# A change to a kernel

A Trainium2 kernel in raw Bass. Each change is traced through the code before it is run; then its result is given, and at the end why.

## The inputs

The reference program's inputs, by name, type and shape:

~~~text
x: float32 [8, 256, 512]
ctx_2048: float32 [8, 256, 512]
L0_xattn_time_decay: float32 [512]
L0_xattn_time_first: float32 [512]
L0_ffn_gate_w: float32 [8, 512]
L0_ffn_w1: float32 [8, 512, 2048]
L0_ffn_b1: float32 [8, 2048]
L0_ffn_w2: float32 [8, 2048, 512]
L0_ffn_b2: float32 [8, 512]
~~~

## The kernel

This version passes the check below. Parts that the changes do not touch are left out, as marked.

~~~python
from contextlib import ExitStack
import concourse.bass as bass
from concourse import mybir
P = 128
F32 = mybir.dt.float32
F16 = mybir.dt.float16
BF16 = mybir.dt.bfloat16
I32 = mybir.dt.int32
U32 = mybir.dt.uint32
ALU = mybir.AluOpType
ACT = mybir.ActivationFunctionType
AX_X = mybir.AxisListType.X
AX_XY = mybir.AxisListType.XY
LN_EPS = 1e-5
LAG_STATES = 1
LAG_INVERSE = 2
LAG_RATIO = 3
LAG_TURN_Y = 6
LAG_RESIDUAL = 7
# ... lines 20 to 25 stand in the diff
        eng.wait_ge(sem, value)
def wkv_moe_kernel(nc, x, ctx_in, time_decay, time_first, gate_w, w1, b1, w2, b2, out):
    B, T, C = x.shape
    E, _, DFF = w1.shape
    TOPK = 2
    N = B * T
    TILES = N // P
    CT = C // P
    GB = 4
    GT = GB * P
    NG = TILES // GB
    RB = GT // T
    SEG = T + 1
    FC = 512
    FT = FC // P
# ... lines 41 to 46 stand in the diff
    out_v = out.rearrange("b t c -> (b t) c").rearrange("(n p) c -> p n c", p=P)
    with ExitStack() as ctx:
        def sb(name, shape, dt):
            return ctx.enter_context(nc.sbuf_tensor(name, shape, dt))
        def sem(name):
            return ctx.enter_context(nc.semaphore(name))
        xa = sb("xa", [P, TILES, C], F32)
        xh = sb("xh", [P, CT, N], F16)
        xl = sb("xl", [P, CT, N], F16)
        stage1 = sb("stage1", [P, CT, FC], F32)
        stage2 = sb("stage2", [P, FT, C], F32)
        ident = sb("ident", [P, P], F32)
        ones = sb("ones", [P, P], F32)
        rows = sb("rows", [P, P], F32)
        b1rows = sb("b1rows", [P, P], F32)
        gate_rows = sb("gate_rows", [E, C], F32)
# ... lines 63 to 70 stand in the diff
        b1T = sb("b1T", [P, E, DFF // P], F32)
        gT = sb("gT", [P, CT, E], F32)
        gres = sb("gres", [P, 2, CT, E], F32)
# ... lines 74 to 84 left out
        logits = sb("logits", [P, TILES, E], F32)
        tot = sb("tot", [P, E], F32)
        top = sb("top", [P, 8], F32)
        topi = sb("topi", [P, 8], U32)
        topf = sb("topf", [P, 8], F32)
        iota = sb("iota", [P, E], F32)
        pick = sb("pick", [P, TOPK, E], F32)
        lsel = sb("lsel", [P, TOPK, TILES], F32)
        lmax = sb("lmax", [P, TILES], F32)
        lexp = sb("lexp", [P, TOPK, TILES], F32)
# ... lines 95 to 113 stand in the diff
        TP = CT * RB * SEG
# ... lines 115 to 129 stand in the diff
        WS = CT * FC
        w1h = yb[:, 0:2 * WS].rearrange("p (a k f) -> p a k f", a=2, k=CT)
        w1l = yb[:, 2 * WS:4 * WS].rearrange("p (a k f) -> p a k f", a=2, k=CT)
        w2h = yb[:, 4 * WS:6 * WS].rearrange("p (a k f) -> p a k f", a=2, k=FT)
        w2l = yb[:, 6 * WS:8 * WS].rearrange("p (a k f) -> p a k f", a=2, k=FT)
        vb = arena_v[:, :].bitcast(F16)
        HS = NB * FT * GT
        hh = vb[:, 0:HS].rearrange("p (n k t) -> p n k t", n=NB, k=FT)
        hl = vb[:, HS:2 * HS].rearrange("p (n k t) -> p n k t", n=NB, k=FT)
        g32 = arena_t[:, 0:FT * GT].rearrange("p (k t) -> p k t", k=FT)
        b2b = arena_t[:, TU:TU + TOPK * C].rearrange("p (k c) -> p k c", k=TOPK)
        bt = arena_t[:, TU + TOPK * C:TU + 2 * TOPK * C].rearrange("p (k c) -> p k c", k=TOPK)
        ps = ctx.enter_context(nc.psum_tensor("ps", [P, 8, 512], F32))
        psK = [ps[:, 0, :], ps[:, 1, :]]
        psV = [ps[:, 2, :], ps[:, 3, :]]
        psY = ps[:, 4, :]
        psX = [ps[:, 5, :], ps[:, 6, :]]
# ... lines 147 to 158 stand in the diff
        d_out = sem("d_out")
        c_pool = sem("c_pool")
        c_id = sem("c_id")
        c_cols = sem("c_cols")
        c_rowsT = sem("c_rowsT")
# ... lines 164 to 169 stand in the diff
        bn_done = sem("bn_done")
        mv_ready = sem("mv_ready")
        lnv_done = sem("lnv_done")
        rstd_ready = sem("rstd_ready")
        nmr_ready = sem("nmr_ready")
# ... lines 175 to 183 stand in the diff
        num_done = sem("num_done")
        den_done = sem("den_done")
        lnd_done = sem("lnd_done")
        r_ready = sem("r_ready")
        y_done = sem("y_done")
# ... lines 189 to 201 left out
        rt = sem("rt")
        top_ready = sem("top_ready")
        l_ready = sem("l_ready")
        lexp_ready = sem("lexp_ready")
        rw_ready = sem("rw_ready")
        rwd_ready = sem("rwd_ready")
# ... lines 208 to 214 stand in the diff
        w2h_ready = sem("w2h_ready")
        w2l_ready = sem("w2l_ready")
        up_mm = sem("up_mm")
        g_ready = sem("g_ready")
        hh_ready = sem("hh_ready")
        hl_ready = sem("hl_ready")
        down_mm = sem("down_mm")
# ... lines 222 to 225 left out
        STEPS = TILES + LAG_LOGIT
# ... lines 227 to 233 stand in the diff
                    if more:
                        early(c + par + 1, 1 - par)
                    up(c + par, par, 1)
                    down(c + par, par, 0)
                    if more:
                        prepare(c + par + 1, 1 - par)
                    if eng is pe_engine:
                        with eng.Fori(1, NB - 1) as n:
                            up(c + par, par, n + 1)
                            down(c + par, par, n)
                    else:
                        for n in range(1, NB - 1):
                            up(c + par, par, n + 1)
                            down(c + par, par, n)
# ... lines 248 to 256 stand in the diff
        @block.sync
        def _(sp):
            for t in range(GB):
                sp.dma_start(xa[:, t, :], x_v[:, t, :]).then_inc(d_x0[t], 16)
            for g in range(NG):
                if g >= 1:
# ... lines 263 to 281 stand in the diff
                load_chunk(0, j, j)
            with sp.Fori(0, CPE) as j:
                load_chunk(1, j, j + CPE)
            with sp.Fori(0, TILES) as t:
                sp.wait_ge(acc_done, t + NCH * TILES + 1)
# ... lines 287 to 289 left out
        def _(pool):
# ... lines 291 to 294 left out
            nc.gpsimd.memset(ones[:, :], 1.0).then_inc(c_pool, 1)
# ... lines 296 to 298 left out
            nc.gpsimd.memset(mask[:, :].rearrange("p (b n) -> p b n", n=SEG)[:, :, 0:2], 0.0).then_inc(c_pool, 1)
# ... lines 300 to 322 stand in the diff
                nc.gpsimd.tensor_scalar(x2n[:, t % 2, :], xa[:, t, :], nm[:, t:t + 1], rs2[:, t:t + 1],
                                        ALU.add, ALU.mult).then_inc(x2n_ready, 1)
            for s in range(STEPS):
                if at(s, LAG_RATIO) is not None:
                    ratio(at(s, LAG_RATIO))
# ... lines 328 to 335 stand in the diff
                    nc.gpsimd.tensor_tensor(bt[:, k, :], b2b[:, k, :], rw[:, k, bass.ds(t, 1)].broadcast_to([P, C]),
                                            ALU.mult).then_inc(b2_step, 1)
                pool.wait_ge(b2_step, t * 3 + 2)
                nc.gpsimd.tensor_tensor(bt[:, 0, :], bt[:, 0, :], bt[:, 1, :], ALU.add).then_inc(b2_step, 1)
# ... lines 340 to 344 left out
        def _(act):
# ... lines 346 to 358 left out
            def first_norm(t):
                g, j = divmod(t, GB)
                act.wait_ge(nmr_ready, g + 1)
                nc.scalar.activation(kn[:, g, j, :], xa[:, t, :], ACT.Identity,
                                     scale=rstd[:, t:t + 1], bias=nmr[:, t:t + 1]).then_inc(kn_ready, 1)
            def keys(u):
# ... lines 365 to 374 stand in the diff
                    wait(act, sq_done, t)
                    nc.scalar.activation(junk, xa[:, t, :], ACT.Square,
                                         bias=nm[:, t:t + 1], accum_out=ssq[:, t:t + 1]).then_inc(sq_done, 1)
# ... lines 378 to 399 left out
            act.wait_ge(c_cols, 1)
# ... lines 401 to 407 stand in the diff
                if at(s, LAG_SPLIT) is not None:
                    high(at(s, LAG_SPLIT))
                variance_and_inverse(at(s, LAG_RESIDUAL), at(s, LAG_INVERSE))
                g, j = s // GB + 1, s % GB
                if g < NG:
                    if j == 0:
                        first_rstd(g)
# ... lines 415 to 446 stand in the diff
                j = t % GB
                wait(dve, mv_ready, t - GB + 1)
# ... lines 449 to 452 left out
            def minus_mean(g):
                dve.wait_ge(rstd_ready, g + 1)
                nc.vector.scalar_tensor_tensor(nmr[:, g * GB:(g + 1) * GB], mv[:, g * GB:(g + 1) * GB, 0], -1.0,
# ... lines 456 to 474 stand in the diff
                                               accum_out=sm[:, t:t + 1]).then_inc(x1_ready, 1)
                dve.wait_ge(x1_ready, t + 1)
                nc.vector.tensor_scalar(nm[:, t:t + 1], sm[:, t:t + 1], -1.0 / C, None, ALU.mult).then_inc(nm_ready, 1)
# ... lines 478 to 491 left out
            dve.wait_ge(c_rowsT, 1)
# ... lines 493 to 505 stand in the diff
                nc.vector.tensor_copy(b1T[:, :, :].rearrange("p e f -> p (e f)"), psM[:, 128:256]).then_inc(c_ready, 1)
# ... lines 507 to 540 left out
            def link(ins):
                step[0] += 1
                ins.then_inc(rt, 1)
                dve.wait_ge(rt, step[0])
# ... lines 545 to 547 left out
            link(nc.vector.max(top[:, :], tot[:, :]))
            nc.vector.max_index(topi[:, :], top[:, :], tot[:, :]).then_inc(top_ready, 1)
# ... lines 550 to 635 stand in the diff
                    dve.wait_ge(down_mm, (c + 1) * TILES + tile + 1)
                    dve.wait_ge(b2_done, tile + 1)
                    dve.wait_ge(acc_done, c * TILES + tile + 1)
                    xt = xa[:, bass.ds(tile, 1), :].rearrange("p a c -> p (a c)")
# ... lines 640 to 648 stand in the diff
            pe.wait_ge(d_rows, 32)
# ... lines 650 to 657 left out
            def turn_k(u):
# ... lines 659 to 662 left out
                for t in range(GB):
                    last = nc.tensor.transpose(psK[j % 2][:, t * P:(t + 1) * P], kn[:, g, t, j * P:(j + 1) * P],
                                               ident[:, :])
                last.then_inc(kT_ready, 1)
            def turn_v(u):
# ... lines 668 to 674 stand in the diff
                last.then_inc(vT_ready, 1)
# ... lines 676 to 715 left out
            pe.wait_ge(lg_done, TILES)
            nc.tensor.matmul(psM[:, 128:128 + TILES * E], ones[:, :], logits[:, :, :].rearrange("p t e -> p (t e)"),
                             start=True, stop=True).then_inc(tot_mm, 1)
# ... lines 719 to 741 stand in the diff
                pe.wait_ge(hl_ready, c * (NB * FT) + n * FT + FT)
                for t in range(GB):
                    pe.wait_ge(acc_done, (c + 1) * TILES + n * GB + t - 1)
                    for f in range(FT):
                        hid_h = hh[:, bass.ds(n, 1), f, t * P:(t + 1) * P].rearrange("p a t -> p (a t)")
                        hid_l = hl[:, bass.ds(n, 1), f, t * P:(t + 1) * P].rearrange("p a t -> p (a t)")
                        nc.tensor.matmul(psB[t % 2], hid_h, w2h[:, par, f, :], start=(f == 0), stop=False)
                        nc.tensor.matmul(psB[t % 2], hid_h, w2l[:, par, f, :], start=False, stop=False)
# ... lines 750 to 756 stand in the diff
def kernel(**inputs):
# ... lines 758 to 763 left out
    for name in _INS:
        a = _np.ascontiguousarray(inputs[name])
        arrays[f"in_{name}_dram"] = a
        args.append(nc.dram_tensor(f"in_{name}_dram", a.shape, _mybir.dt.from_np(a.dtype), kind="ExternalInput").ap())
    for i, (shape, dtype) in enumerate(_OUTS):
        dt = _mybir.dt.from_np(_np.dtype(dtype))
        args.append(nc.dram_tensor(f"out_{i}_dram", shape, dt, kind="ExternalOutput").ap())
# ... lines 771 to 773 left out
~~~

## The check

Each version is built for the chip and then run in the instruction-level simulator with its race detector on. The run must end, and the outputs must be finite and agree with the reference within bounds. A version can fail by a data race, a semaphore race, a deadlock, NaN or inf, wrong values, a read of memory that it has not written, or a refusal by the build. The simulator fills memory that was never written with NaN and refuses most reads of bytes that still belong to an earlier tile.

## Change 1, to the kernel above

~~~diff
--- before.py
+++ after.py
@@ -20,6 +20,7 @@
 LAG_NORM = 8
 LAG_SPLIT = 9
 LAG_LOGIT = 10
+U_MAX = 80.0
 X_SCALE = 1024.0
 def wait(eng, sem, value):
     if not (isinstance(value, int) and value <= 0):
@@ -41,6 +42,7 @@
     CPE = DFF // FC
     NCH = TOPK * CPE
     NB = N // GT
+    HID, W2, NS = FT, FT + 1, FT + 2
     assert NB == 4 and FT == 4 and CT == 4 and GB == 4 and C == 512 and NCH % 2 == 0
     x_v = x.rearrange("b t c -> (b t) c").rearrange("(n p) c -> p n c", p=P)
     v_v = ctx_in.rearrange("b t c -> (b t) c").rearrange("(n p) c -> p n c", p=P)
@@ -63,8 +65,10 @@
         cols = sb("cols", [P, 2 * CT], F32)
         edec = sb("edec", [P, CT], F32)
         dcol = sb("dcol", [P, CT], F32)
-        um = sb("um", [P, CT], F32)
-        nup = sb("nup", [P, CT], F32)
+        bonus = sb("bonus", [P, CT], F32)
+        half = sb("half", [P, CT], F32)
+        minus_half = sb("minus_half", [P, CT], F32)
+        ebonus = sb("ebonus", [P, CT], F32)
         mask = sb("mask", [P, RB * SEG], F32)
         decay = sb("decay", [P, CT, RB * SEG], F32)
         eps = sb("eps", [P, 1], F32)
@@ -95,19 +99,18 @@
         lsum = sb("lsum", [P, TILES], F32)
         linv = sb("linv", [P, TILES], F32)
         rw = sb("rw", [P, TOPK, TILES], F32)
-        ptmp = sb("ptmp", [P, TILES, E], F32)
-        b1tmp = sb("b1tmp", [P, DFF // P, E], F32)
+        ptmp = sb("ptmp", [P, TOPK, TILES, E], F32)
+        b1tmp = sb("b1tmp", [P, TOPK, DFF // P, E], F32)
         b1c = sb("b1c", [P, TOPK, DFF // P], F32)
         mb = sb("mb", [P, TOPK], F32)
         mb2 = sb("mb2", [P, NCH], F32)
-        mx = sb("mx", [P, NCH, 2], F32)
-        q = sb("q", [P, NCH, 3], F32)
-        eb = sb("eb", [P, 2, 3], I32)
-        eh = sb("eh", [P, 2, 3], I32)
-        ei = sb("ei", [P, 2, 3], I32)
-        scale = sb("scale", [P, 2, 3], F32)
-        descale = sb("descale", [P, 2, 3], F32)
-        gsc = sb("gsc", [P, 2], F32)
+        mx = sb("mx", [P, NCH, NS], F32)
+        q = sb("q", [P, NCH, NS], F32)
+        mq = sb("mq", [P, NCH], F32)
+        eb = sb("eb", [P, 2, NS], I32)
+        scale = sb("scale", [P, 2, NS], F32)
+        descale = sb("descale", [P, 2, NS], F32)
+        gsc = sb("gsc", [P, 2, FT], F32)
         bias = sb("bias", [P, 2, FT], F32)
         rwc = sb("rwc", [P, NCH, TILES], F32)
         rwd = sb("rwd", [P, 2, TILES], F32)
@@ -115,15 +118,13 @@
         TU = CT * GT
         arena_y = sb("arena_y", [P, NG * TU], F32)
         arena_v = sb("arena_v", [P, NG * TU], F32)
-        arena_t = sb("arena_t", [P, 2 * TU + 2 * TP], F32)
+        arena_t = sb("arena_t", [P, TU + 3 * TP], F32)
         arena_s = sb("arena_s", [P, 3 * C], F32)
         kn = arena_y[:, :].rearrange("p (g t c) -> p g t c", g=NG, t=GB)
         yT = arena_y[:, :].rearrange("p (g k n) -> p g k n", g=NG, k=CT)
         vn = arena_v[:, :].rearrange("p (n c) -> p n c", c=C)
         ek = arena_t[:, 0:TU].rearrange("p (k n) -> p k n", k=CT)
-        ekv = arena_t[:, TU:2 * TU].rearrange("p (k n) -> p k n", k=CT)
-        s1 = arena_t[:, 2 * TU:2 * TU + TP].rearrange("p (k n) -> p k n", k=CT)
-        sv = arena_t[:, 2 * TU + TP:2 * TU + 2 * TP].rearrange("p (k n) -> p k n", k=CT)
+        s1, eav, sv = [arena_t[:, TU + i * TP:TU + (i + 1) * TP].rearrange("p (k n) -> p k n", k=CT) for i in range(3)]
         x2n = arena_s[:, 0:2 * C].rearrange("p (a c) -> p a c", a=2)
         junk = arena_s[:, 2 * C:3 * C]
         yb = arena_y[:, :].bitcast(F16)
@@ -147,12 +148,13 @@
         psM = ps[:, 7, :]
         psA = [ps[:, n, :] for n in range(FT)]
         psB = [ps[:, 4, :], ps[:, 5, :]]
-        psS = ps[:, 6, 0:3]
+        psS = ps[:, 6, 0:NS]
         d_x0 = [sem(f"d_x0_{t}") for t in range(GB)]
         d_x = [sem(f"d_x{g}") for g in range(1, NG)]
         d_v = [sem(f"d_v{g}") for g in range(NG)]
         d_rows = sem("d_rows")
         d_gate = sem("d_gate")
+        d_w1f = [sem(f"d_w1f{f}") for f in range(FT)]
         d_w1 = sem("d_w1")
         d_w2 = sem("d_w2")
         d_b2 = sem("d_b2")
@@ -164,6 +166,7 @@
         c_edec = sem("c_edec")
         c_dcol = sem("c_dcol")
         c_dve = sem("c_dve")
+        c_bonus = sem("c_bonus")
         c_gateT = sem("c_gateT")
         c_g3 = sem("c_g3")
         c_ready = sem("c_ready")
@@ -175,9 +178,8 @@
         kn_ready = sem("kn_ready")
         kT_ready = sem("kT_ready")
         vT_ready = sem("vT_ready")
-        ek_ready = sem("ek_ready")
+        k1_ready = sem("k1_ready")
         keys_ready = sem("keys_ready")
-        sv_in = sem("sv_in")
         v_used = sem("v_used")
         sv_ready = sem("sv_ready")
         s1_ready = sem("s1_ready")
@@ -208,7 +210,10 @@
         mx_done = sem("mx_done")
         q_ready = sem("q_ready")
         sum_ready = sem("sum_ready")
-        sc_step = sem("sc_step")
+        eb_ready = sem("eb_ready")
+        de_ready = sem("de_ready")
+        gsc_ready = sem("gsc_ready")
+        bias_ready = sem("bias_ready")
         sc_ready = sem("sc_ready")
         w1h_ready = sem("w1h_ready")
         w1l_ready = sem("w1l_ready")
@@ -227,7 +232,7 @@
         def at(s, lag):
             return s - lag if 0 <= s - lag < TILES else None
         pe_engine = nc.tensor
-        def walk_chunks(eng, up, down, early, prepare):
+        def walk_chunks(eng, up, down, early, prepare, start):
             def pair(c, last):
                 for par in range(2):
                     more = not (last and par == 1)
@@ -248,9 +253,7 @@
                     if more:
                         up(c + par + 1, 1 - par, 0)
                     down(c + par, par, NB - 1)
-            early(0, 0)
-            prepare(0, 0)
-            up(0, 0, 0)
+            start()
             with eng.Fori(0, NCH // 2 - 1) as i:
                 pair(2 * i, False)
             pair(NCH - 2, True)
@@ -263,19 +266,24 @@
                     sp.dma_start(xa[:, g * GB:(g + 1) * GB, :], x_v[:, g * GB:(g + 1) * GB, :]).then_inc(d_x[g - 1], 16)
                 sp.dma_start(vn[:, g * GB:(g + 1) * GB, :], v_v[:, g * GB:(g + 1) * GB, :]).then_inc(d_v[g], 16)
             sp.wait_ge(top_ready, 1)
-            picked = [sp.value_load(topi[0:1, k:k + 1], min_val=0, max_val=E - 1) for k in range(TOPK)]
+            picked = [sp.value_load(topi[0:1, 0:1], min_val=0, max_val=E - 1)]
+            def w1_part(k, j):
+                return w1[bass.ds(picked[k], 1), :, bass.ds(j * FC, FC)].rearrange("e (k p) f -> p (e k) f", p=P)
+            def w2_part(k, j):
+                return w2[bass.ds(picked[k], 1), bass.ds(j * FC, FC), :].rearrange("e (k p) d -> p (e k) d", p=P)
             def load_chunk(k, j, c):
-                wait(sp, w1h_ready, c)
-                wait(sp, w1l_ready, c)
-                sp.dma_start(stage1[:, :, :],
-                             w1[bass.ds(picked[k], 1), :, bass.ds(j * FC, FC)]
-                             .rearrange("e (k p) f -> p (e k) f", p=P)).then_inc(d_w1, 16)
-                wait(sp, w2h_ready, c)
-                wait(sp, w2l_ready, c)
-                sp.dma_start(stage2[:, :, :],
-                             w2[bass.ds(picked[k], 1), bass.ds(j * FC, FC), :]
-                             .rearrange("e (k p) d -> p (e k) d", p=P)).then_inc(d_w2, 16)
-            load_chunk(0, 0, 0)
+                sp.wait_ge(w1h_ready, c * FT)
+                sp.wait_ge(w1l_ready, c * FT)
+                sp.dma_start(stage1[:, :, :], w1_part(k, j)).then_inc(d_w1, 16)
+                sp.wait_ge(w2h_ready, c)
+                sp.wait_ge(w2l_ready, c)
+                sp.dma_start(stage2[:, :, :], w2_part(k, j)).then_inc(d_w2, 16)
+            for f in range(FT):
+                sp.dma_start(stage1[:, :, f * P:(f + 1) * P],
+                             w1[bass.ds(picked[0], 1), :, f * P:(f + 1) * P]
+                             .rearrange("e (k p) f -> p (e k) f", p=P)).then_inc(d_w1f[f], 16)
+            sp.dma_start(stage2[:, :, :], w2_part(0, 0)).then_inc(d_w2, 16)
+            picked.append(sp.value_load(topi[0:1, 1:2], min_val=0, max_val=E - 1))
             for k in range(TOPK):
                 sp.dma_start(b2b[:, k, :], b2[bass.ds(picked[k], 1), :].broadcast_to([P, C])).then_inc(d_b2, 16)
             with sp.Fori(1, CPE) as j:
@@ -300,23 +308,23 @@
             nc.gpsimd.memset(s1.rearrange("p k (b n) -> p (k b) n", n=SEG)[:, :, 0:1], 1.0).then_inc(c_pool, 1)
             for e in range(E):
                 nc.gpsimd.memset(iota[:, e:e + 1], float(e)).then_inc(c_pool, 1)
-            def shifted(buf, j):
-                return buf[:, j, :].rearrange("p (b n) -> p b n", n=SEG)[:, :, 0:T]
-            def sums(u):
+            def rows_of(buf, j):
+                return buf[:, j, :].rearrange("p (b n) -> p b n", n=T)
+            def padded(buf, j):
+                return buf[:, j, :].rearrange("p (b n) -> p b n", n=SEG)
+            def denominator(u):
                 j = u % CT
-                pool.wait_ge(sv_ready, u + 1)
-                num = ekv[:, j, :].rearrange("p (b n) -> p b n", n=T)
-                nc.gpsimd.tensor_tensor(num, num, shifted(sv, j), ALU.add).then_inc(num_done, 1)
+                pool.wait_ge(keys_ready, u + 1)
                 pool.wait_ge(s1_ready, u + 1)
-                den = ek[:, j, :].rearrange("p (b n) -> p b n", n=T)
-                nc.gpsimd.tensor_tensor(den, den, shifted(s1, j), ALU.add).then_inc(den_done, 1)
+                nc.gpsimd.tensor_tensor(rows_of(ek, j), rows_of(ek, j), padded(s1, j)[:, :, 0:T],
+                                        ALU.add).then_inc(den_done, 1)
             def ratio(u):
                 g, j = divmod(u, CT)
                 pool.wait_ge(r_ready, u + 1)
                 pool.wait_ge(num_done, u + 1)
                 if j == 0:
                     pool.wait_ge(kT_ready, g * CT + CT)
-                nc.gpsimd.tensor_tensor(yT[:, g, j, :], ekv[:, j, :], ek[:, j, :], ALU.mult).then_inc(y_done, 1)
+                nc.gpsimd.tensor_tensor(rows_of(yT[:, g], j), padded(eav, j)[:, :, 1:SEG], rows_of(ek, j), ALU.mult).then_inc(y_done, 1)
             def second_norm(t):
                 pool.wait_ge(rs2_ready, t + 1)
                 wait(pool, x2T_ready, t - 1)
@@ -328,8 +336,8 @@
                 if at(s, LAG_NORM) is not None:
                     second_norm(at(s, LAG_NORM))
                 if at(s, LAG_STATES) is not None:
-                    sums(at(s, LAG_STATES))
-            pool.wait_ge(rw_ready, 1)
+                    denominator(at(s, LAG_STATES))
+            pool.wait_ge(rw_ready, TOPK)
             pool.wait_ge(d_b2, 16 * TOPK)
             with pool.Fori(0, TILES) as t:
                 for k in range(TOPK):
@@ -365,10 +373,10 @@
                 j = u % CT
                 act.wait_ge(kT_ready, u + 1)
                 wait(act, y_done, u - CT + 1)
-                nc.scalar.activation(ek[:, j, :], psK[j % 2], ACT.Exp, bias=um[:, j:j + 1]).then_inc(ek_ready, 1)
                 nc.scalar.activation(s1[:, j, :].rearrange("p (b n) -> p b n", n=SEG)[:, :, 1:SEG],
                                      psK[j % 2].rearrange("p (b n) -> p b n", n=T), ACT.Exp,
-                                     bias=nup[:, j:j + 1]).then_inc(keys_ready, 1)
+                                     bias=minus_half[:, j:j + 1]).then_inc(k1_ready, 1)
+                nc.scalar.activation(ek[:, j, :], psK[j % 2], ACT.Exp, bias=half[:, j:j + 1]).then_inc(keys_ready, 1)
             def variance_and_inverse(t, u):
                 if t is not None:
                     act.wait_ge(nm_ready, t + 1)
@@ -401,7 +409,8 @@
             nc.scalar.activation(edec[:, :], cols[:, 0:CT], ACT.Exp).then_inc(c_edec, 1)
             act.wait_ge(c_edec, 1)
             nc.scalar.activation(dcol[:, :], edec[:, :], ACT.Exp, scale=-1.0).then_inc(c_dcol, 1)
-            act.wait_ge(c_dve, 2)
+            act.wait_ge(c_bonus, 3)
+            nc.scalar.activation(ebonus[:, :], bonus[:, :], ACT.Exp).then_inc(c_bonus, 1)
             for s in range(STEPS):
                 if at(s, 0) is not None:
                     keys(at(s, 0))
@@ -415,32 +424,57 @@
                     if j == 1 or j == 2:
                         first_norm(g * GB + 2 * (j - 1))
                         first_norm(g * GB + 2 * (j - 1) + 1)
-            act.wait_ge(l_ready, 1)
+            act.wait_ge(l_ready, TOPK)
             nc.scalar.activation(lexp[:, :, :], lsel[:, :, :], ACT.Exp, scale=1.0 / X_SCALE).then_inc(lexp_ready, 1)
             nc.scalar.preload_act_table(ACT.Gelu_apprx_tanh)
             def early(c, par):
                 pass
             def prepare(c, par):
-                act.wait_ge(sc_ready, c + 1)
-                wait(act, up_mm, (c - 1) * NB * FT)
-                nc.scalar.activation(w1h[:, par, :, :], stage1[:, :, :], ACT.Identity,
-                                     scale=scale[:, par, 0:1]).then_inc(w1h_ready, 1)
-                wait(act, down_mm, c * TILES)
+                act.wait_ge(up_mm, (c - 1) * (NB * FT) + 1)
+                act.wait_ge(sc_ready, c + NS)
+                for f in range(FT):
+                    high_w1(par, f)
+                act.wait_ge(down_mm, c * TILES)
+                high_w2(par)
+            def high_w1(par, f):
+                nc.scalar.activation(w1h[:, par, :, f * P:(f + 1) * P], stage1[:, :, f * P:(f + 1) * P],
+                                     ACT.Identity, scale=scale[:, par, f:f + 1]).then_inc(w1h_ready, 1)
+            def high_w2(par):
                 nc.scalar.activation(w2h[:, par, :, :], stage2[:, :, :], ACT.Identity,
-                                     scale=scale[:, par, 1:2]).then_inc(w2h_ready, 1)
+                                     scale=scale[:, par, W2:W2 + 1]).then_inc(w2h_ready, 1)
             def up(c, par, n):
+                if isinstance(n, int) and n == 0:
+                    act.wait_ge(gsc_ready, c + FT)
+                    act.wait_ge(bias_ready, c + 1)
                 for f in range(FT):
                     u = c * (NB * FT) + n * FT + f
                     act.wait_ge(up_mm, u + 1)
                     wait(act, hl_ready, u - FT + 1)
-                    nc.scalar.activation(g32[:, f, :], psA[f], ACT.Gelu_apprx_tanh,
-                                         scale=gsc[:, par:par + 1],
-                                         bias=bias[:, par, f:f + 1]).then_inc(g_ready, 1)
+                    gelu(par, f)
                     act.wait_ge(g_ready, u + 1)
                     act.wait_ge(down_mm, c * TILES + n * GB + GB)
-                    nc.scalar.activation(hh[:, bass.ds(n, 1), f, :].rearrange("p a t -> p (a t)"), g32[:, f, :],
-                                         ACT.Identity, scale=scale[:, par, 2:3]).then_inc(hh_ready, 1)
-            walk_chunks(act, up, lambda c, par, n: None, early, prepare)
+                    high_hidden(par, n, f)
+            def gelu(par, f):
+                nc.scalar.activation(g32[:, f, :], psA[f], ACT.Gelu_apprx_tanh, scale=gsc[:, par, f:f + 1],
+                                     bias=bias[:, par, f:f + 1]).then_inc(g_ready, 1)
+            def high_hidden(par, n, f):
+                nc.scalar.activation(hh[:, n, f, :], g32[:, f, :], ACT.Identity,
+                                     scale=scale[:, par, HID:HID + 1]).then_inc(hh_ready, 1)
+            def start():
+                for f in range(FT):
+                    act.wait_ge(sc_ready, f + 1)
+                    high_w1(0, f)
+                act.wait_ge(bias_ready, 1)
+                for f in range(FT):
+                    act.wait_ge(gsc_ready, f + 1)
+                    act.wait_ge(up_mm, f + 1)
+                    gelu(0, f)
+                    act.wait_ge(sc_ready, HID + 1)
+                    act.wait_ge(g_ready, f + 1)
+                    high_hidden(0, 0, f)
+                act.wait_ge(sc_ready, W2 + 1)
+                high_w2(0)
+            walk_chunks(act, up, lambda c, par, n: None, early, prepare, start)
         @block.vector
         def _(dve):
             def statistics(t):
@@ -456,19 +490,24 @@
                                                rstd[:, g * GB:(g + 1) * GB], ALU.mult, ALU.mult).then_inc(nmr_ready, 1)
             def states(u):
                 j = u % CT
-                dve.wait_ge(keys_ready, u + 1)
+                dve.wait_ge(k1_ready, u + 1)
                 dve.wait_ge(vT_ready, u + 1)
                 vt = psV[j % 2].rearrange("p (b n) -> p b n", n=T)
+                s13 = s1[:, j, :].rearrange("p (b n) -> p b n", n=SEG)
+                eav3 = eav[:, j, :].rearrange("p (b n) -> p b n", n=SEG)
                 sv3 = sv[:, j, :].rearrange("p (b n) -> p b n", n=SEG)
-                s13 = s1[:, j, :].rearrange("p (b n) -> p b n", n=SEG)
-                nc.vector.tensor_copy(sv3[:, :, 0], vt[:, :, 0]).then_inc(sv_in, 1)
-                nc.vector.tensor_tensor(sv3[:, :, 1:SEG], s13[:, :, 1:SEG], vt, ALU.mult).then_inc(sv_in, 1)
-                nc.vector.tensor_tensor(ekv[:, j, :], ek[:, j, :], psV[j % 2], ALU.mult).then_inc(v_used, 1)
-                dve.wait_ge(sv_in, 2 * u + 2)
-                nc.vector.tensor_tensor_scan(sv[:, j, :], decay[:, j, :], sv[:, j, :], 0.0,
+                nc.vector.tensor_tensor(eav3[:, :, 1:SEG], s13[:, :, 1:SEG], vt, ALU.mult).then_inc(v_used, 1)
+                nc.vector.tensor_copy(eav3[:, :, 0], vt[:, :, 0]).then_inc(v_used, 1)
+                dve.wait_ge(v_used, 2 * u + 2)
+                nc.vector.tensor_tensor_scan(sv[:, j, :], decay[:, j, :], eav[:, j, :], 0.0,
                                              ALU.mult, ALU.add).then_inc(sv_ready, 1)
                 nc.vector.tensor_tensor_scan(s1[:, j, :], decay[:, j, :], s1[:, j, :], 0.0,
                                              ALU.mult, ALU.add).then_inc(s1_ready, 1)
+                dve.wait_ge(sv_ready, u + 1)
+                if u == 0:
+                    dve.wait_ge(c_bonus, 4)
+                nc.vector.scalar_tensor_tensor(eav3[:, :, 1:SEG], eav3[:, :, 1:SEG], ebonus[:, j:j + 1],
+                                               sv3[:, :, 0:T], ALU.mult, ALU.add).then_inc(num_done, 1)
             def residual(t):
                 dve.wait_ge(yT_ready, t + 1)
                 nc.vector.scalar_tensor_tensor(xa[:, t, :], psY, 1.0, xa[:, t, :], ALU.mult, ALU.add,
@@ -493,13 +532,15 @@
             nc.vector.tensor_copy(cols[:, :], psM[:, 0:2 * CT]).then_inc(c_cols, 1)
             minus_mean(0)
             dve.wait_ge(c_cols, 1)
-            nc.vector.tensor_scalar(um[:, :], cols[:, CT:2 * CT], 0.0, None, ALU.min).then_inc(c_dve, 1)
-            nc.vector.tensor_scalar(nup[:, :], cols[:, CT:2 * CT], 0.0, -1.0, ALU.max, ALU.mult).then_inc(c_dve, 1)
+            nc.vector.tensor_scalar(bonus[:, :], cols[:, CT:2 * CT], U_MAX, -U_MAX, ALU.min, ALU.max).then_inc(c_bonus, 1)
+            dve.wait_ge(c_bonus, 1)
+            nc.vector.tensor_scalar(half[:, :], bonus[:, :], 0.5, None, ALU.mult).then_inc(c_bonus, 1)
+            nc.vector.tensor_scalar(minus_half[:, :], bonus[:, :], -0.5, None, ALU.mult).then_inc(c_bonus, 1)
             dve.wait_ge(c_pool, 6 + E)
             dve.wait_ge(c_dcol, 1)
             for j in range(CT):
                 nc.vector.tensor_scalar(decay[:, j, :], mask[:, :], dcol[:, j:j + 1], None, ALU.mult).then_inc(c_dve, 1)
-            dve.wait_ge(c_dve, 2 + CT)
+            dve.wait_ge(c_dve, CT)
             def gate_parts():
                 dve.wait_ge(c_gateT, 1)
                 nc.vector.tensor_copy(gT[:, :, :], psM[:, 64:64 + CT * E].rearrange("p (k e) -> p k e", k=CT)).then_inc(c_g3, 1)
@@ -550,86 +591,145 @@
             dve.wait_ge(top_ready, 1)
             link(nc.vector.tensor_copy(topf[:, :], topi[:, :]))
             for k in range(TOPK):
-                link(nc.vector.tensor_scalar(pick[:, k, :], iota[:, :], topf[:, k:k + 1], None, ALU.is_equal))
+                nc.vector.tensor_scalar(pick[:, k, :], iota[:, :], topf[:, k:k + 1], None, ALU.is_equal).then_inc(rt, 1)
+            step[0] += TOPK
+            dve.wait_ge(rt, step[0])
             for k in range(TOPK):
-                link(nc.vector.tensor_tensor(b1tmp[:, :, :], b1T[:, :, :].rearrange("p e f -> p f e"),
-                                             pick[:, k:k + 1, :].broadcast_to([P, DFF // P, E]), ALU.mult))
-                link(nc.vector.tensor_reduce(b1c[:, k, :], b1tmp[:, :, :], AX_X, ALU.add))
-                link(nc.vector.tensor_reduce(mb[:, k:k + 1], b1c[:, k, :], AX_X, ALU.max, apply_absolute_value=True))
-                link(nc.vector.tensor_tensor(mb[:, k:k + 1], mb[:, k:k + 1], mb[:, k:k + 1], ALU.mult))
-                link(nc.vector.tensor_scalar(mb2[:, k * CPE:(k + 1) * CPE], mb[:, k:k + 1].broadcast_to([P, CPE]),
-                                             2.0, None, ALU.mult))
+                nc.vector.tensor_tensor(ptmp[:, k, :, :], logits[:, :, :],
+                                        pick[:, k:k + 1, :].broadcast_to([P, TILES, E]), ALU.mult).then_inc(rt, 1)
+            step[0] += TOPK
+            dve.wait_ge(rt, step[0])
+            link(nc.vector.tensor_reduce(lsel[:, :, :], ptmp[:, :, :, :], AX_X, ALU.add))
+            link(nc.vector.tensor_tensor(lmax[:, :], lsel[:, 0, :], lsel[:, 1, :], ALU.max))
+            for k in range(TOPK):
+                nc.vector.tensor_tensor(lsel[:, k, :], lsel[:, k, :], lmax[:, :], ALU.subtract).then_inc(l_ready, 1)
+            for k in range(TOPK):
+                nc.vector.tensor_tensor(b1tmp[:, k, :, :], b1T[:, :, :].rearrange("p e f -> p f e"),
+                                        pick[:, k:k + 1, :].broadcast_to([P, DFF // P, E]), ALU.mult).then_inc(rt, 1)
+            step[0] += TOPK
+            dve.wait_ge(rt, step[0])
+            link(nc.vector.tensor_reduce(b1c[:, :, :], b1tmp[:, :, :, :], AX_X, ALU.add))
+            def bound_b1():
+                link(nc.vector.tensor_reduce(mb[:, :], b1c[:, :, :], AX_X, ALU.max, apply_absolute_value=True))
+                link(nc.vector.scalar_tensor_tensor(mb[:, :], mb[:, :], 4.0, mb[:, :], ALU.mult, ALU.mult))
+                link(nc.vector.tensor_copy(mb2[:, :].rearrange("p (k c) -> p k c", k=TOPK),
+                                           mb[:, :].rearrange("p (k c) -> p k c", c=1).broadcast_to([P, TOPK, CPE])))
             def router_weights():
-                for k in range(TOPK):
-                    link(nc.vector.tensor_tensor(ptmp[:, :, :], logits[:, :, :],
-                                                 pick[:, k:k + 1, :].broadcast_to([P, TILES, E]), ALU.mult))
-                    link(nc.vector.tensor_reduce(lsel[:, k, :], ptmp[:, :, :], AX_X, ALU.add))
-                link(nc.vector.tensor_tensor(lmax[:, :], lsel[:, 0, :], lsel[:, 1, :], ALU.max))
-                link(nc.vector.tensor_tensor(lsel[:, 0, :], lsel[:, 0, :], lmax[:, :], ALU.subtract))
-                nc.vector.tensor_tensor(lsel[:, 1, :], lsel[:, 1, :], lmax[:, :], ALU.subtract).then_inc(l_ready, 1)
                 dve.wait_ge(lexp_ready, 1)
                 link(nc.vector.tensor_tensor(lsum[:, :], lexp[:, 0, :], lexp[:, 1, :], ALU.add))
                 link(nc.vector.reciprocal(linv[:, :], lsum[:, :]))
-                link(nc.vector.tensor_tensor(rw[:, 0, :], lexp[:, 0, :], linv[:, :], ALU.mult))
-                nc.vector.tensor_tensor(rw[:, 1, :], lexp[:, 1, :], linv[:, :], ALU.mult).then_inc(rw_ready, 1)
-                dve.wait_ge(rw_ready, 1)
                 for k in range(TOPK):
-                    for c in range(k * CPE, (k + 1) * CPE):
-                        nc.vector.tensor_copy(rwc[:, c, :], rw[:, k, :]).then_inc(rt, 1)
-                        step[0] += 1
+                    nc.vector.tensor_tensor(rw[:, k, :], lexp[:, k, :], linv[:, :], ALU.mult).then_inc(rw_ready, 1)
+                dve.wait_ge(rw_ready, TOPK)
+                for k in range(TOPK):
+                    nc.vector.tensor_copy(rwc[:, k * CPE:(k + 1) * CPE, :],
+                                          rw[:, k:k + 1, :].broadcast_to([P, CPE, TILES])).then_inc(rt, 1)
+                step[0] += TOPK
                 dve.wait_ge(rt, step[0])
+            def scales(lo, hi, par, summed):
+                dve.wait_ge(sum_ready, summed)
+                nc.vector.tensor_scalar(eb[:, par, lo:hi], psS[:, lo:hi].bitcast(I32), 1, 0x7F800000,
+                                        ALU.logical_shift_right, ALU.bitwise_and).then_inc(eb_ready, 1)
+                dve.wait_ge(eb_ready, summed)
+                nc.vector.tensor_scalar(scale[:, par, lo:hi].bitcast(I32), eb[:, par, lo:hi], -1.0,
+                                        float((268 - 64) << 23), ALU.mult, ALU.add).then_inc(sc_ready, 1)
+                return nc.vector.tensor_scalar(descale[:, par, lo:hi].bitcast(I32), eb[:, par, lo:hi],
+                                               float((64 - 14) << 23), None, ALU.add)
+            def undo_up(lo, hi, par):
+                return nc.vector.tensor_scalar(gsc[:, par, lo:hi], descale[:, par, lo:hi], 1.0 / X_SCALE, None, ALU.mult)
+            def low_w1(c, par, f):
+                dve.wait_ge(w1h_ready, c * FT + f + 1)
+                nc.vector.scalar_tensor_tensor(w1l[:, par, :, f * P:(f + 1) * P], stage1[:, :, f * P:(f + 1) * P],
+                                               scale[:, par, f:f + 1], w1h[:, par, :, f * P:(f + 1) * P],
+                                               ALU.mult, ALU.subtract).then_inc(w1l_ready, 1)
+            def low_w2(c, par):
+                dve.wait_ge(w2h_ready, c + 1)
+                nc.vector.scalar_tensor_tensor(w2l[:, par, :, :], stage2[:, :, :], scale[:, par, W2:W2 + 1],
+                                               w2h[:, par, :, :], ALU.mult, ALU.subtract).then_inc(w2l_ready, 1)
+            def copy_bias(c, par):
+                nc.vector.tensor_copy(bias[:, par, :], b1c[:, :, :].rearrange("p k f -> p (k f)")
+                                      [:, bass.ds(c * FT, FT)]).then_inc(bias_ready, 1)
+            def bound_tile(f):
+                dve.wait_ge(d_w1f[f], 16)
+                nc.vector.tensor_reduce(mx[:, 0, f:f + 1], stage1[:, :, f * P:(f + 1) * P], AX_XY, ALU.max,
+                                        apply_absolute_value=True).then_inc(mx_done, 1)
+                dve.wait_ge(mx_done, f + 1)
+                nc.vector.scalar_tensor_tensor(q[:, 0, f:f + 1], mx[:, 0, f:f + 1], 2.0, mx[:, 0, f:f + 1],
+                                               ALU.mult, ALU.mult).then_inc(q_ready, 1)
+            def scale_tile(f):
+                scales(f, f + 1, 0, f + 1).then_inc(de_ready, 1)
+                dve.wait_ge(de_ready, f + 1)
+                undo_up(f, f + 1, 0).then_inc(gsc_ready, 1)
+            def start():
+                copy_bias(0, 0)
+                bound_tile(0)
+                scale_tile(0)
+                for f in range(1, FT):
+                    bound_tile(f)
+                    low_w1(0, 0, f - 1)
+                    scale_tile(f)
+                low_w1(0, 0, FT - 1)
+                bound_b1()
+                dve.wait_ge(q_ready, FT)
+                nc.vector.tensor_reduce(mq[:, 0:1], q[:, 0, 0:FT], AX_X, ALU.max).then_inc(mx_done, 1)
+                dve.wait_ge(mx_done, FT + 1)
+                nc.vector.scalar_tensor_tensor(q[:, 0, HID:HID + 1], mq[:, 0:1], 2.0 * C * CT, mb2[:, 0:1],
+                                               ALU.mult, ALU.add).then_inc(q_ready, 1)
+                scales(HID, HID + 1, 0, HID + 1).then_inc(de_ready, 1)
+                dve.wait_ge(d_w2, 16)
+                nc.vector.tensor_reduce(mx[:, 0, W2:W2 + 1], stage2[:, :, :], AX_XY, ALU.max,
+                                        apply_absolute_value=True).then_inc(mx_done, 1)
+                dve.wait_ge(mx_done, FT + 2)
+                nc.vector.scalar_tensor_tensor(q[:, 0, W2:W2 + 1], mx[:, 0, W2:W2 + 1], 2.0, mx[:, 0, W2:W2 + 1],
+                                               ALU.mult, ALU.mult).then_inc(q_ready, 1)
+                router_weights()
+                up(0, 0, 0)
+                scales(W2, NS, 0, NS).then_inc(de_ready, 1)
+                dve.wait_ge(de_ready, NS)
+                low_w2(0, 0)
             def early(c, par):
-                dve.wait_ge(d_w1, c * 16 + 16)
-                nc.vector.tensor_reduce(mx[:, bass.ds(c, 1), 0], stage1[:, :, :], AX_XY, ALU.max,
+                dve.wait_ge(d_w1, c * 16)
+                count = FT + 2 + (c - 1) * 3
+                nc.vector.tensor_reduce(mx[:, bass.ds(c, 1), 0:FT].rearrange("p a c -> p (a c)"),
+                                        stage1[:, :, :].rearrange("p k (f u) -> p f k u", f=FT), AX_XY, ALU.max,
                                         apply_absolute_value=True).then_inc(mx_done, 1)
                 dve.wait_ge(d_w2, c * 16 + 16)
-                nc.vector.tensor_reduce(mx[:, bass.ds(c, 1), 1], stage2[:, :, :], AX_XY, ALU.max,
+                nc.vector.tensor_reduce(mx[:, bass.ds(c, 1), W2], stage2[:, :, :], AX_XY, ALU.max,
                                         apply_absolute_value=True).then_inc(mx_done, 1)
-                dve.wait_ge(mx_done, c * 3 + 2)
-                mc = mx[:, bass.ds(c, 1), :].rearrange("p a c -> p (a c)")
-                nc.vector.tensor_tensor(q[:, bass.ds(c, 1), 0:2].rearrange("p a c -> p (a c)"), mc, mc,
-                                        ALU.mult).then_inc(mx_done, 1)
-                dve.wait_ge(mx_done, c * 3 + 3)
-                nc.vector.scalar_tensor_tensor(q[:, bass.ds(c, 1), 2], q[:, bass.ds(c, 1), 0], 2.0 * C * CT,
+                dve.wait_ge(mx_done, count + 2)
+                def columns(buf, lo, hi):
+                    return buf[:, bass.ds(c, 1), lo:hi].rearrange("p a c -> p (a c)")
+                count_q = NS + (c - 1) * 3
+                nc.vector.scalar_tensor_tensor(columns(q, 0, FT), columns(mx, 0, FT), 2.0, columns(mx, 0, FT),
+                                               ALU.mult, ALU.mult).then_inc(q_ready, 1)
+                nc.vector.scalar_tensor_tensor(columns(q, W2, NS), columns(mx, W2, NS), 2.0, columns(mx, W2, NS),
+                                               ALU.mult, ALU.mult).then_inc(q_ready, 1)
+                dve.wait_ge(q_ready, count_q + 1)
+                nc.vector.tensor_reduce(mq[:, bass.ds(c, 1)], columns(q, 0, FT), AX_X, ALU.max).then_inc(mx_done, 1)
+                dve.wait_ge(mx_done, count + 3)
+                nc.vector.scalar_tensor_tensor(columns(q, HID, HID + 1), mq[:, bass.ds(c, 1)], 2.0 * C * CT,
                                                mb2[:, bass.ds(c, 1)], ALU.mult, ALU.add).then_inc(q_ready, 1)
             def prepare(c, par):
-                def row(buf):
-                    return buf[:, par, :]
-                def small(k, ins):
-                    ins.then_inc(sc_step, 1)
-                    dve.wait_ge(sc_step, c * SMALL + k)
-                SMALL = 8
-                dve.wait_ge(sum_ready, c + 1)
-                wait(dve, g_ready, c * NB * FT - NB * FT)
-                wait(dve, hl_ready, c * NB * FT - NB * FT)
-                nc.vector.tensor_copy(bias[:, par, :], b1c[:, :, :].rearrange("p k f -> p (k f)")
-                                      [:, bass.ds(c * FT, FT)]).then_inc(sc_step, 1)
-                small(2, nc.vector.tensor_scalar(row(eb), psS.bitcast(I32), 23, None, ALU.logical_shift_right))
-                small(3, nc.vector.tensor_scalar(row(eh), row(eb), 129.0, None, ALU.add))
-                small(4, nc.vector.tensor_scalar(row(eb), row(eh), 1, None, ALU.logical_shift_right))
-                small(5, nc.vector.tensor_scalar(row(ei), row(eb), -1.0, 268.0, ALU.mult, ALU.add))
-                small(6, nc.vector.tensor_scalar(row(scale).bitcast(I32), row(ei), 23, None, ALU.logical_shift_left))
-                small(7, nc.vector.tensor_scalar(row(eh), row(eb), -14.0, None, ALU.add))
-                small(8, nc.vector.tensor_scalar(row(descale).bitcast(I32), row(eh), 23, None, ALU.logical_shift_left))
-                nc.vector.tensor_scalar(gsc[:, par:par + 1], descale[:, par, 0:1], 1.0 / X_SCALE, None,
-                                        ALU.mult).then_inc(sc_ready, 1)
-                dve.wait_ge(w1h_ready, c + 1)
-                nc.vector.scalar_tensor_tensor(w1l[:, par, :, :], stage1[:, :, :], scale[:, par, 0:1],
-                                               w1h[:, par, :, :], ALU.mult, ALU.subtract).then_inc(w1l_ready, 1)
-                dve.wait_ge(w2h_ready, c + 1)
-                nc.vector.scalar_tensor_tensor(w2l[:, par, :, :], stage2[:, :, :], scale[:, par, 1:2],
-                                               w2h[:, par, :, :], ALU.mult, ALU.subtract).then_inc(w2l_ready, 1)
+                dve.wait_ge(g_ready, (c - 1) * (NB * FT) + 1)
+                dve.wait_ge(hl_ready, (c - 1) * (NB * FT) + 1)
+                copy_bias(c, par)
+                scales(0, NS, par, c + NS).then_inc(de_ready, 1)
+                dve.wait_ge(de_ready, c + NS)
+                undo_up(0, FT, par).then_inc(gsc_ready, 1)
+                for f in range(FT):
+                    low_w1(c, par, f)
+                low_w2(c, par)
             def up(c, par, n):
                 for f in range(FT):
                     dve.wait_ge(hh_ready, c * (NB * FT) + n * FT + f + 1)
                     nc.vector.scalar_tensor_tensor(hl[:, bass.ds(n, 1), f, :].rearrange("p a t -> p (a t)"),
-                                                   g32[:, f, :], scale[:, par, 2:3],
+                                                   g32[:, f, :], scale[:, par, HID:HID + 1],
                                                    hh[:, bass.ds(n, 1), f, :].rearrange("p a t -> p (a t)"),
                                                    ALU.mult, ALU.subtract).then_inc(hl_ready, 1)
             def down(c, par, n):
                 if n == 0:
                     nc.vector.tensor_scalar(rwd[:, par, :], rwc[:, bass.ds(c, 1), :].rearrange("p a c -> p (a c)"),
-                                            descale[:, par, 1:2], descale[:, par, 2:3], ALU.mult, ALU.mult).then_inc(rwd_ready, 1)
+                                            descale[:, par, HID:HID + 1], descale[:, par, W2:W2 + 1], ALU.mult, ALU.mult).then_inc(rwd_ready, 1)
                     dve.wait_ge(rwd_ready, c + 1)
                 for t in range(GB):
                     tile = n * GB + t
@@ -640,9 +740,8 @@
                     nc.vector.scalar_tensor_tensor(xt, psB[t % 2],
                                                    rwd[:, par, tile:tile + 1],
                                                    xt, ALU.mult, ALU.add).then_inc(acc_done, 1)
-            router_weights()
             dve.sem_inc(acc_done, TILES)
-            walk_chunks(dve, up, down, early, prepare)
+            walk_chunks(dve, up, down, early, prepare, start)
         @block.tensor
         def _(pe):
             pe.wait_ge(c_id, 1)
@@ -668,7 +767,7 @@
                 g, j = divmod(u, CT)
                 if j == 0:
                     pe.wait_ge(d_v[g], 16)
-                wait(pe, v_used, u - 1)
+                wait(pe, v_used, 2 * u - 2)
                 for t in range(GB):
                     last = nc.tensor.transpose(psV[j % 2][:, t * P:(t + 1) * P], vn[:, g * GB + t, j * P:(j + 1) * P],
                                                ident[:, :])
@@ -719,23 +818,36 @@
             def early(c, par):
                 pass
             def prepare(c, par):
-                pe.wait_ge(q_ready, c + 1)
+                pe.wait_ge(q_ready, NS + c * 3)
                 nc.tensor.matmul(psS, ones[:, :], q[:, bass.ds(c, 1), :].rearrange("p a c -> p (a c)"),
                                  start=True, stop=True).then_inc(sum_ready, 1)
+            def sum_one(col):
+                pe.wait_ge(q_ready, col + 1)
+                nc.tensor.matmul(psS[:, col:col + 1], ones[:, :], q[:, 0, col:col + 1],
+                                 start=True, stop=True).then_inc(sum_ready, 1)
+            def up_tile(par, n, f):
+                def tokens(part, k):
+                    return part[:, k, bass.ds(n * GT, GT)]
+                for k in range(CT):
+                    a_h = w1h[:, par, k, f * P:(f + 1) * P]
+                    a_l = w1l[:, par, k, f * P:(f + 1) * P]
+                    nc.tensor.matmul(psA[f], a_h, tokens(xh, k), start=(k == 0), stop=False)
+                    nc.tensor.matmul(psA[f], a_h, tokens(xl, k), start=False, stop=False)
+                    last = nc.tensor.matmul(psA[f], a_l, tokens(xh, k), start=False, stop=(k == CT - 1))
+                last.then_inc(up_mm, 1)
             def up(c, par, n):
                 if isinstance(n, int) and n == 0:
-                    pe.wait_ge(w1l_ready, c + 1)
-                def tokens(part, k):
-                    return part[:, k, bass.ds(n * GT, GT)]
+                    pe.wait_ge(w1l_ready, c * FT + FT)
                 for f in range(FT):
                     wait(pe, g_ready, c * (NB * FT) + n * FT + f - FT + 1)
-                    for k in range(CT):
-                        a_h = w1h[:, par, k, f * P:(f + 1) * P]
-                        a_l = w1l[:, par, k, f * P:(f + 1) * P]
-                        nc.tensor.matmul(psA[f], a_h, tokens(xh, k), start=(k == 0), stop=False)
-                        nc.tensor.matmul(psA[f], a_h, tokens(xl, k), start=False, stop=False)
-                        last = nc.tensor.matmul(psA[f], a_l, tokens(xh, k), start=False, stop=(k == CT - 1))
-                    last.then_inc(up_mm, 1)
+                    up_tile(par, n, f)
+            def start():
+                sum_one(0)
+                for f in range(FT):
+                    sum_one(f + 1)
+                    pe.wait_ge(w1l_ready, f + 1)
+                    up_tile(0, 0, f)
+                sum_one(W2)
             def down(c, par, n):
                 if isinstance(n, int) and n == 0:
                     pe.wait_ge(w2l_ready, c + 1)
@@ -750,7 +862,7 @@
                         last = nc.tensor.matmul(psB[t % 2], hid_l, w2h[:, par, f, :], start=False, stop=(f == FT - 1))
                     last.then_inc(down_mm, 1)
             pe.sem_inc(down_mm, TILES)
-            walk_chunks(pe, up, down, early, prepare)
+            walk_chunks(pe, up, down, early, prepare, start)
 _INS = ['x', 'ctx_2048', 'L0_xattn_time_decay', 'L0_xattn_time_first', 'L0_ffn_gate_w', 'L0_ffn_w1', 'L0_ffn_b1',
         'L0_ffn_w2', 'L0_ffn_b2']
 _OUTS = [((8, 256, 512), 'float32')]
~~~

### Trace

1. Hunks in order.
 - U_MAX is added; `HID, W2, NS` = 4, 5, 6.
 - um/nup become bonus, half, minus_half, ebonus. ptmp and b1tmp gain a TOPK axis, mx/q/scale tables widen to NS, and mq is new.
 - arena_t goes from 2TU+2TP to TU+3TP, with s1, eav, sv at TU, TU+TP, TU+2TP. psS is bank 6, columns 0:6.
 - Semaphores: d_w1f[4], c_bonus, k1_ready, eb/de/gsc/bias_ready come in; ek_ready, sv_in, sc_step go.
 - walk_chunks takes `start`. SP splits chunk 0 of w1 into four DMAs.
 - Pool: denominator and ratio. ACT: keys order, ebonus, chunk 0 start. DVE: states, bonus, routing, scales, start, early, prepare. PE: v_used count, sum_one, up_tile, start.

2. Sizes. T=256, SEG=257, RB=2, so TP=4·2·257=2056 and TU=2048. arena_t goes from 8208 to 8216 floats, +32 bytes. ptmp and b1tmp double, a few hundred bytes each. Lines 74 to 84 hide some tensors, so no total can be formed; growth is about 1.3 KB. b2b and bt end at TU+2048, inside s1 (up to TU+2056). The b2b DMA follows `top_ready`, which depends on every ratio and logit, so s1 is dead by then.

3. WKV algebra. s1 input is exp(k-u/2), ek is exp(k+u/2). The numerator is eav·e^u + sv[0:T] = exp(k+u/2)v + previous state. The denominator is ek + s1[0:T]. Both carry the common factor e^(-u/2). Segment position 0: s1 is memset to 1 and eav is v0; mask zeroes decay at 0 and 1. First output: (ek·v0+v0)/(ek+1)=v0. State 1 = exp(k0-u/2)v0, correct for the second token. sv is fully written by the scan before it is read. Clamp `U_MAX, -U_MAX, ALU.min, ALU.max` gives [-80,80]; e^80 fits fp32.

4. WKV order, u=0. ACT increments k1_ready, then keys_ready. DVE waits k1_ready 1 and vT_ready 1, writes eav twice (v_used 2), waits `2 * u + 2` = 2, scans sv and s1, waits sv_ready 1 and c_bonus 4, then writes eav in place (num_done 1). Pool's denominator waits keys_ready and s1_ready; ratio waits num_done and r_ready.
 Can eav[j] be overwritten at u=4 while ratio(0) reads it? ACT keys(4) waits y_done 1 before its write of s1, and DVE waits k1_ready 5, so no. The same chain covers ek, s1 and sv.

5. psV reuse. PE at u=2 waits v_used 2·2-2=2: both reads of u=0 done. At u=15 it waits 28, which is units 0 to 13. Closed. The psK wait is in left-out lines 659-662; the second psK read still carries keys_ready, as before.

6. c_bonus. DVE increments to 1, waits for it, and increments twice more; ACT waits 3, increments to 4. The ACT increment is ordered behind all three DVE ones, so no wait has two possible sources. half and minus_half are written before keys. Decay now waits c_dve CT=4, matching four increments.

7. Routing. Pick, ptmp, lsel and lmax are each separated by waits on rt with step[0] raised equally. l_ready gets 2 and ACT waits TOPK. rw_ready gets 2; Pool and DVE wait TOPK. bound_b1 and router_weights are traced in call order, so rt counts stay aligned. The Trainium skill's VectorE page warns that a same-engine read after write needs a wait; each chain has one.

8. Scale bits. Old: ((E0+129)>>1). New q is twice the old, so E=E0+1 and (E0+129)>>1 = (E>>1)+64. `bits >> 1 & 0x7F800000` yields (E>>1)<<23. The scale constant 268-64=204 and descale 64-14=50 match the old 268 and 14. The Trainium skill's scalar-operand page says DVE arithmetic is fp32; these values are multiples of 2^23 with at most 8 significant bits and stay below 2^31, so they are exact. Both bit ops are raw-bit ops in one instruction. mb2 is 4·mb² and HID takes 2·C·CT·mq with doubled q, so the sum is consistently doubled.

9. Chunk 0 counts on DVE. bound_tile(0): mx_done 1, q_ready 1. PE sum_one(0) gives sum_ready 1. scale_tile(0): eb, sc, de, gsc all 1. Through f=3: all 4. mq: mx_done 5 = FT+1. HID: q_ready 5, sum_ready 5, eb 5. W2: mx_done 6 = FT+2, q_ready 6, then sum_ready 6, eb/sc/de 6. Each wait matches.

10. Can sum_one(f+1) write bank 6 while DVE reads psS column f? The PSUM page of the Trainium skill says same-bank access by two engines collides at any address. q_ready f+2 is raised after scale_tile(f), which holds at `dve.wait_ge(eb_ready, summed)` after its psS read. sum_one(5) waits q_ready 6, raised after the HID read. In the loop all of q for c+1 comes after the eb wait of c. Also, `start=True` clears only bits, and each group is one matmul. Closed.

11. Start deadlock? ACT: four high_w1 on sc_ready 1 to 4; DVE low_w1(f) needs w1h f+1; PE up_tile(f) needs w1l f+1. PE sum_one(4) needs q_ready 5, reached after low_w1(3), whose w1h 4 ACT has given. ACT high_hidden needs sc_ready 5, from sum_ready 5. PE does that sum before up_tile(3). DVE up(0,0,0) needs hh_ready 4, then scales(W2) needs sum_ready 6, which PE reaches after up_tile(3). ACT then gets sc_ready 6, high_w2, and low_w2 follows. No cycle. router_weights needs lexp_ready, issued on ACT before start.

12. Removed guard: in `start`, chunk 0's high_hidden for n=0 no longer waits on down_mm. hh aliases vn; gelu waits up_mm f+1, and these matmuls follow the V transposes on PE. The TensorE page states matmuls complete in program order. w1h aliases yT; sc_ready 1 depends on the PE sum after all routing.

13. Loop counts. c=1: d_w1 16 (chunk 0 used d_w1f); mx_done count 6, waits 8 and 9; q_ready 7 then total 9 = NS+3; sum_ready 7 = c+NS; gsc 5 = c+FT; bias 2; w1l 8. c=7: q_ready 27 after 6+7·3. SP for chunk 1 waits w1h and w1l 4, then w2h and w2l 1; one load per stage is in flight.

14. Parity reuse at chunk c: DVE waits g_ready and hl_ready (c-1)·16+1, so all gelu and hidden reads of c-2 are done before bias, gsc, scale are rewritten. ACT waits up_mm (c-1)·16+1 and down_mm c·TILES (offset TILES included), freeing w1h and w2h. PE raised those at the previous chunk's first tile and at chunk c-2's last, so they are reachable.

15. Operands. `hh[:, n, f, :]` has integer n, because non-PE engines unroll. `"p k (f u) -> p f k u"` with XY leaves [P,4]. q columns 0:4, 4, 5 are all written before the six-column matmul. DMA parts are 512-byte runs inside stage1.

16. No fault was found. The riskiest new access is the per-column sum in bank 6 against the DVE read, closed by the eb_ready wait before the next q_ready. What remains is numeric tolerance, the immediate encoding of the mask, and unseen users of removed names. Forecast: it passes.

Verdict before the run: it passes the check (chance of passing: 86 in 100).

### Result

The version passed the check.

## Why change 1 passed

A near version failed with a data race:

~~~text
RaceCondition: Single-core race (core 0)
READ(arena_t) without proper synchronization with prior op WRITE(arena_t) which is Activation instruction #19, but this READ is only synchronized with Activation instructions through #18.
Prior Instruction I-419 : ACT Activation out=[dt.float32@arena_t_set+512:[[8216, 128], [1, 512]]] in=[dt.float32@ps_set+512:[[4096, 128], [1, 512]], dt.float32@half_set+1:[[4, 128], [1, 1]], 1, 0] func=ActivationFunctionType.Exp  update:S[keys_ready]++1
[cut]
~~~

From that version to this one (the hunks that bear on the fault; 5 others are left out):

~~~diff
--- before.py
+++ after.py
@@ -316,4 +315,5 @@
             def denominator(u):
                 j = u % CT
+                pool.wait_ge(keys_ready, u + 1)
                 pool.wait_ge(s1_ready, u + 1)
                 nc.gpsimd.tensor_tensor(rows_of(ek, j), rows_of(ek, j), padded(s1, j)[:, :, 0:T],
~~~

The easiest place to break is `ek`. The change makes ACT write `s1` first (`k1_ready`) and `ek` second (`keys_ready`), while DVE starts on `dve.wait_ge(k1_ready, u + 1)`. So, through `k1_ready`, `s1_ready` carries ACT's progress only up to the `s1` write. Pool's `denominator` reads both buffers, and `pool.wait_ge(keys_ready, u + 1)` supplies the missing order for `ek`.

The near version lacks that wait. Its message names I-419, an Activation writing `arena_t` at +512 from `ps_set+512` with bias `half_set+1` and update `keys_ready`: this is the `ek` write for j=1. The read is ordered only through Activation #18, likely the `s1` write just before #19. The message does not name the reader; it is likely `denominator`, whose remaining `s1_ready` wait here reaches ACT only as far as the `s1` write that raised `k1_ready`.

In the kernel before the change, `ek_ready` came before `keys_ready`, DVE waited on `keys_ready`, and Pool inherited the order of both writes through `sv_ready` and `s1_ready`.

The deciding rule comes from the code and the message: a wait covers an engine only up to the instruction whose increment it reaches. Whether the near version would read stale `ek` on a chip is not run.

The trace in hindsight. Step 4 decided it: it records that DVE goes on at `k1_ready` and that Pool waits for both `keys_ready` and `s1_ready`. It does not say that `s1_ready` alone would miss the `ek` write; its closing sentence about `ek` concerns reuse at u=4.

Recounted: `arena_t` 8208 to 8216 floats; the `v_used` wait is 28 at u=15; chunk 1 waits `mx_done` 8 and 9, and its sum needs `q_ready` 9; chunk 7 needs 27; the exponent constants 204 and 50 match 268-64 and 64-14.

Steps 2 and 5 touch left-out lines. The result settles step 16's doubt on removed names and step 2's space, and, in the simulator, step 16's doubts on tolerance and the mask immediate.

To carry over. When a change swaps two writes on one engine and lets a middle engine start after the first, check that every later reader of the second buffer waits on that write's own semaphore or is ordered behind that write by another chain of waits, since the path through the middle engine may no longer cover it.
